# A change to a kernel

A Trainium2 kernel in raw Bass. Each change is traced through the code before it is run; then its result is given, and at the end why.

## The inputs

The reference program's inputs, by name, type and shape:

~~~text
x: float32 [16, 256, 256]
cond_1024: float32 [16, 256]
fside_BxS_0: float32 [16, 256]
mask_BxS_bk0: bool [16, 256]
L0_cond_ada_w: float32 [256, 1536]
L0_cond_ada_b: float32 [1536]
L0_cond_ssm_w1: float32 [256, 256]
L0_cond_ssm_b1: float32 [256]
L0_cond_ssm_w2: float32 [256, 256]
L0_cond_ssm_b2: float32 [256]
L0_cond_ff_w1: float32 [256, 512]
L0_cond_ff_b1: float32 [512]
L0_cond_ff_w2: float32 [512, 256]
L0_cond_ff_b2: float32 [256]
L1_cond_W_mod: float32 [256, 1536]
L1_cond_b_mod: float32 [1536]
L1_cond_W_qkv: float32 [256, 3072]
L1_cond_W_out: float32 [1024, 256]
L1_cond_b_out: float32 [256]
L1_cond_W1: float32 [256, 1024]
L1_cond_b1: float32 [1024]
L1_cond_W2: float32 [1024, 256]
L1_cond_b2: float32 [256]
L2_cond_ada_w: float32 [256, 768]
L2_cond_ada_b: float32 [768]
L2_cond_ssm_w1: float32 [256, 256]
L2_cond_ssm_b1: float32 [256]
L2_cond_ssm_w2: float32 [256, 256]
L2_cond_ssm_b2: float32 [256]
L2_cond_bwd_w1: float32 [256, 256]
L2_cond_bwd_b1: float32 [256]
L2_cond_bwd_w2: float32 [256, 256]
L2_cond_bwd_b2: float32 [256]
L2_cond_ffada_w: float32 [256, 768]
L2_cond_ffada_b: float32 [768]
L2_cond_ff_w1: float32 [256, 512]
L2_cond_ff_b1: float32 [512]
L2_cond_ff_w2: float32 [512, 256]
L2_cond_ff_b2: float32 [256]
L3_cond_Wq: float32 [256, 256]
L3_cond_bq: float32 [256]
L3_cond_Wk: float32 [256, 256]
L3_cond_bk: float32 [256]
L3_cond_Wv: float32 [256, 256]
L3_cond_bv: float32 [256]
L3_cond_W1: float32 [256, 1024]
L3_cond_b1: float32 [1024]
L3_cond_W2: float32 [1024, 256]
L3_cond_b2: float32 [256]
L3_cond_Wc: float32 [512, 1536]
L3_cond_bc: float32 [1536]
L3_cond_ln1_g: float32 [256]
L3_cond_ln1_b: float32 [256]
L3_cond_ln2_g: float32 [256]
L3_cond_ln2_b: float32 [256]
~~~

## The kernel

This version passes the check below. Parts that the changes do not touch are left out, as marked.

~~~python
from contextlib import ExitStack
import concourse.bass as bass
from concourse import mybir
ALU = mybir.AluOpType
ACT = mybir.ActivationFunctionType
F32 = mybir.dt.float32
F32R = mybir.dt.float32r
I32 = mybir.dt.int32
U8 = mybir.dt.uint8
AX_X = mybir.AxisListType.X
P = 128
BATCH, SEQ, D = 16, 256, 256
TPB = SEQ // P
DC = D // P
ROWW = TPB * D
HEADS, DH = 16, 64
# ... lines 17 to 20 left out
GW = GB * SEQ
NPH = 8
# ... lines 23 to 26 left out
def bass_cond_blocks(nc, t, out):
# ... lines 28 to 73 left out
    with ctx:
        def sb(name, shape, dt=F32, scope=ctx):
            return scope.enter_context(nc.sbuf_tensor(name, shape, dt))
# ... lines 77 to 80 left out
        mod = sb("mod", [P, NPH, 2, DC, BATCH])
# ... lines 82 to 110 left out
        aT = [sb(f"aT{k}", [P, DC, SEQ], F32R, att) for k in ("hi", "lo")]
        prob = [sb(f"prob{i}", [P, TPB, SEQ], scope=att) for i in range(2)]
        qk = [[sb(f"qk{k}{i}", [P, 2 * SEQ], F32R, att) for k in ("hi", "lo")] for i in range(2)]
        VP = 4 * DH
        vv = sb("vv", [P, TPB, PAIRS * VP], F32R, att)
        of = sb("of", [P, SEQ], scope=att)
        oc = sb("oc", [P, SEQ], scope=att)
        prob += [sb(f"prob{i}", [P, TPB, SEQ], scope=att) for i in range(2, 4)]
        pt = [[sb(f"pt{k}{i}", [P, 2 * SEQ], F32R, att) for k in ("hi", "lo")] for i in range(4)]
        oT = [[sb(f"oT{k}{i}", [P, SEQ], F32R, att) for k in ("hi", "lo")] for i in range(2)]
# ... lines 121 to 150 left out
        bank = [ctx.enter_context(nc.psum_tensor(f"bank{i}", [P, 512], F32)) for i in range(2)]
# ... lines 152 to 172 left out
        ln_xn = sem("ln_xn"); ln_tp = sem("ln_tp"); ln_nf = sem("ln_nf"); ln_lo = sem("ln_lo"); ln_full = sem("ln_full"); prob_act = sem("prob_act"); pt_half = sem("pt_half")
# ... lines 174 to 177 left out
        o_corr = sem("o_corr"); o_sum = sem("o_sum"); q_scaled = sem("q_scaled")
# ... lines 179 to 182 left out
        pt_lo = sem("pt_lo"); pv_mm = sem("pv_mm"); o_hi = sem("o_hi"); o_lo = sem("o_lo")
        out_mm = sem("out_mm"); ay_taken = sem("ay_taken"); axb_ready = sem("axb_ready")
# ... lines 185 to 188 left out
        def end_prologue(eng, signs=True):
# ... lines 190 to 243 left out
        def weights_hi(dve, p, s):
            if p < NPH:
                views = slice_views(p, s)
                dve.wait_ge(w_loaded, LOAD_BASE[p] + 16 * len(views) * (s + 1))
                if p == L1_ATTN:
                    n = min(max(INNER - s * (3 * INNER // SLICES[p]), 0), 3 * INNER // SLICES[p])
                    if n:
                        st = views[0][1]
                        dve.tensor_scalar(st[:, :, 0:n], st[:, :, 0:n], float(DH) ** -0.5, None, ALU.mult
# ... lines 253 to 257 left out
        def weights_lo(pool, p, s):
            if p < NPH:
                pool.wait_ge(w_hi, SLICE_BASE[p] + s + 1)
                for _, st, hi, lo in slice_views(p, s):
                    last = pool.tensor_tensor(lo, st, hi.bitcast(F32), ALU.subtract)
# ... lines 263 to 282 left out
        def ln_rsqrt(pool, p, b, j, n=1):
            u = p * BATCH + b
            pool.wait_ge(ln_mv, u + n)
            pool.tensor_scalar(vareps[:, j:j + n, :], meanvar[:, j:j + n, :, 1], EPS[p], None, ALU.add).then_inc(ln_ve, n)
            pool.wait_ge(ln_ve, u + n)
            pool.tensor_tensor(rstd[:, j:j + n, :], vareps[:, j:j + n, :], mhalf[:, j:j + n, :], ALU.pow).then_inc(ln_rstd, n)
        def ln_norm(eng, p, b, j):
            u = p * BATCH + b
            eng.wait_ge(ln_rstd, u + 1)
            if not early(u, sets(p, b)):
                eng.wait_ge(ln_tp, u + 1 - sets(p, b))
            for k in range(TPB):
                last = eng.tensor_scalar(xn[j][:, k * D:(k + 1) * D], x[:, bass.ds(b * ROWW + k * D, D)],
                                         meanvar[:, j, k, 0:1], rstd[:, j, k:k + 1], ALU.subtract, ALU.mult)
# ... lines 297 to 308 left out
        def t_bank(p, b, j):
            if p == L1_ATTN:
                return T_BANKS[0] if early(b, 1) else bank[0]
            if p == L1_ATTN + 1 and early(b, GB):
                return PROJ[j]
            return T_BANKS[0] if lone_bank(p, b) else T_BANKS[j]
        def lone_bank(p, b):
            return p == 0 or p == 1 and early(b, 2 * GB)
        def ln_transpose(pe, p, b, j):
            u = p * BATCH + b
            pe.wait_ge(ln_xn, u + 1)
            if not early(u, 1):
                pe.wait_ge(ln_lo, u if p == 0 or p == 1 and early(b, 2 * GB + 1) else u + 1 - sets(p, b))
            if p == 1 and isinstance(b, int) and b == 2 * GB + 1:
                pe.wait_ge(c_done, len(STEPS))
            T = t_bank(p, b, j)
            for c in range(DC):
                for k in range(TPB):
                    last = pe.transpose(T[:, c * SEQ + k * P:c * SEQ + (k + 1) * P],
                                        xn[j][:, k * D + c * P:k * D + (c + 1) * P], ident[:, :])
            last.then_inc(ln_tp, 1)
        def ln_modulate(act, p, b, j, hi, parts=range(DC)):
            u = p * BATCH + b
            T = t_bank(p, b, j)
            act.wait_ge(ln_tp, u + 1)
            if not early(u, sets(p, b)):
                act.wait_ge(ln_lo, u + 1 - sets(p, b))
            for c in parts:
                for dst in (hi[c], T[:, c * SEQ:(c + 1) * SEQ]):
                    last = act.activation(dst, T[:, c * SEQ:(c + 1) * SEQ], ACT.Identity,
                                          scale=mod[:, p, 0, c, bass.ds(b, 1)],
                                          bias=mod[:, p, 1, c, bass.ds(b, 1)])
            if DC - 1 in parts:
                last.then_inc(ln_nf, 1)
        def ln_rest(dve, p, b, j, hi, lo):
            dve.wait_ge(ln_nf, p * BATCH + b + 1)
            dve.tensor_tensor(lo, t_bank(p, b, j)[:, :].rearrange("p (c r) -> p c r", c=DC), hi.bitcast(F32),
                              ALU.subtract).then_inc(ln_lo, 1)
# ... lines 347 to 385 left out
        def cond_step_vector(dve, k):
# ... lines 387 to 392 left out
            if kind == "rows":
# ... lines 394 to 397 left out
                dve.tensor_tensor(crow[:, at:at + w], c_bank(k)[0:BATCH, 0:w], abrow[:, at:at + w], ALU.add
# ... lines 399 to 401 left out
            if L2_SSM in PHASES_OF[m]:
                then(dve.tensor_tensor(b2row[:, 0:D], b2row[:, 0:D], bwdrow[:, :], ALU.add))
            for n, p in enumerate(PHASES_OF[m]):
# ... lines 405 to 408 left out
                else:
                    dve.tensor_tensor(gbrow[:, n * D:(n + 1) * D], ga, own, ALU.mult)
                block3 = p >= L3_ATTN
                j = p - L3_ATTN
                one = gain[:, j, :, :] if block3 else mod[:, p, 0, :, :]
                sh = be[:, j, :, :] if block3 else mod[:, p, 1, :, :]
                dve.tensor_scalar(one, turned[:, n, 0, :, :], 1.0, None, ALU.add)
                last = dve.tensor_copy(sh, turned[:, n, 1, :, :])
                if block3:
                    then(last)
                    for c in range(DC):
                        g, b = (vecs[:, LN_AT[v, j] + c:LN_AT[v, j] + c + 1] for v in "gb")
                        dve.tensor_scalar(mod[:, p, 0, c, :], gain[:, j, c, :], g, None, ALU.mult)
                        last = dve.scalar_tensor_tensor(mod[:, p, 1, c, :], gain[:, j, c, :], b, be[:, j, c, :],
                                                        ALU.mult, ALU.add)
# ... lines 424 to 462 left out
        def ff_hidden(pe, p, g, i, c):
            w1, _ = w_tiles(p)
            n = chunk_no(p, g, c)
            if c == 0:
                pe.wait_ge(ln_lo, p * BATCH + GB * g + GB)
# ... lines 468 to 473 left out
        def ff_activate(act, p, g, i, c):
# ... lines 475 to 480 left out
            for dst in (hh[r], U_BANKS[r]):
                last = act.activation(dst[:, :], U_BANKS[r][:, :], ACTF[p], bias=vecs[:, at:at + 1])
            last.then_inc(h_act, 1)
        def ff_rest(dve, p, g, i, c):
            n, r = chunk_no(p, g, c), ring(p, i, c)
            dve.wait_ge(h_act, n + 1)
            dve.tensor_tensor(hl[r][:, :], U_BANKS[r][:, :], hh[r][:, :].bitcast(F32), ALU.subtract).then_inc(h_lo, 1)
# ... lines 488 to 504 left out
        def ff_take(dve, p, g, i):
            for j in range(GB):
# ... lines 507 to 511 left out
                dve.tensor_tensor(rows_of(upd[:, j, :]), rows_of(Y_BANKS[j][:, :]), gate_row(i, j, half),
                                  ALU.add if half else ALU.mult).then_inc(y_taken, 1)
        def ff_add(pool, p, g):
            for j in range(GB):
                n = GB * (GROUP_BASE[p] + g) + j
                b = GB * g + j
                if p == L3_FF:
                    pool.wait_ge(gated2, n - GB * GROUP_BASE[L3_FF] + 1)
                    pool.tensor_tensor(xs(b), xs(b), act2[:, j, :], ALU.add).then_inc(x_new, 1)
# ... lines 521 to 523 left out
                if p == L2_SSM:
                    pool.tensor_tensor(act2[:, j, :], upd[:, j, :], xb[:, j, :], ALU.add).then_inc(x_tmp, 1)
                else:
                    pool.tensor_tensor(xs(b), upd[:, j, :], xb[:, j, :], ALU.add).then_inc(x_new, 1)
# ... lines 528 to 540 left out
        def ff_gate2(pool, p, g, i):
            for j in range(GB):
                pool.wait_ge(gate_loaded[GB * i + j], gate_count(p, g, i))
                pool.wait_ge(gelu2, GB * g + j + 1)
                pool.tensor_tensor(rows_of(act2[:, j, :]), rows_of(act2[:, j, :]), gate_row(i, j, 0),
                                   ALU.mult).then_inc(gated2, 1)
        def nT_unit(i, j):
            return [m[:, :, j * SEQ:(j + 1) * SEQ] for m in nT[i]]
# ... lines 549 to 554 left out
        def ln_unit(name, eng, p, g, i, j):
# ... lines 556 to 559 left out
            if name == "scalar":
# ... lines 561 to 564 left out
                ln_modulate(eng, p, b, j, [hi[:, c, :] for c in range(DC)])
            if name == "vector":
                ln_rest(eng, p, b, j, hi, lo)
        def head_unit(name, eng, p, b):
            hi, lo = nT_unit(0, b) if p in HID else (m[:, :, :] for m in aT)
            if name == "tensor":
                ln_transpose(eng, p, b, b)
            if name == "scalar":
                ln_modulate(eng, p, b, b, [hi[:, c, :] for c in range(DC)])
            if name == "vector":
                ln_rest(eng, p, b, b, hi, lo)
# ... lines 576 to 586 left out
        def ff_body(name):
            def body(eng, p, g, i, left):
# ... lines 589 to 672 left out
                if name == "gpsimd":
# ... lines 674 to 683 left out
                            weights_lo(eng, p + 1, s)
                    if not last_norms:
                        pool_norms(eng, norms)
                    for s in early_lo if C <= GB else late_lo[:-1]:
                        weights_lo(eng, p + 1, s)
                    if p != L3_FF:
                        for j in range(GB):
                            eng.wait_ge(gate_loaded[GB * i + j], gate_count(p, g, i))
                            if not early(GROUP_BASE[p] + g, 1):
                                eng.wait_ge(x_new, GB * (GROUP_BASE[p] + g))
                            eng.tensor_tensor(rows_of(xb[:, j, :]), rows_of(xs(GB * g + j)), gate_row(i, j, 1),
                                              ALU.add).then_inc(xb_ready, 1)
                    for s in late_lo[-1:]:
                        weights_lo(eng, p + 1, s)
                    if left == 0 and p == L3_FF:
                        ff_gate2(eng, p, g, i)
                    if left == 0 and not goes_on:
                        ff_add(eng, p, g)
                if name == "sync":
                    if g == 0:
                        weights_load(eng, p + 1, 0)
                    for j in range(GB):
                        if not early(GROUP_BASE[p] + g, 2):
                            eng.wait_ge(x_new, GB * (GROUP_BASE[p] + g - 1))
                        if p == 0 and g == 0 and j == 0:
                            eng.wait_ge(c_stored, 16 * STORED[0])
                        eng.dma_start(gates[:, GB * i + j, :],
                                      gate_scratch[p, bass.ds(GB * g + j, 1), :].to_broadcast([P, 2 * D])
                                      ).then_inc(gate_loaded[GB * i + j], 16)
                    for s in loads_of(p, g):
                        weights_load(eng, p + 1, s)
                    if p == 0:
                        cond_sync(eng, g)
                    if p == L3_FF:
                        if prev:
                            x_store(eng, p, g - 1)
                        if left == 0:
                            x_store(eng, p, g)
            return body
        def x_store(sp, p, g):
            for j in range(GB):
                b = GB * g + j
                sp.wait_ge(x_new, GB * (GROUP_BASE[p] + g) + j + 1)
                sp.dma_start(out[bass.ds(b, 1), :, :].rearrange("b (k p) d -> p (b k) d", p=P),
                             xs(b).rearrange("p (k d) -> p k d", k=TPB)).then_inc(x_stored, 16)
        def ff_norms(name, eng, p, g):
            ns = [(p, GB * g + j, j) for j in range(GB)]
            if name == "vector":
                for n in ns:
                    ln_stats(eng, *n)
                for n in ns:
                    ln_norm(eng, *n)
            if name == "gpsimd":
                pool_norms(eng, ns)
        def ff_start(name, eng, p):
            ah = ahead_of(p)
            f = {"tensor": ff_hidden, "scalar": ff_activate, "vector": ff_rest}.get(name)
            if p == 0 and name == "vector":
                eng.wait_ge(x_mid, 16)
            for g in range(ah):
                if g or p == 0:
                    for j in range(GB):
                        ln_unit(name, eng, p, g, g % 2, j)
                ff_norms(name, eng, p, g + 1)
                if f and not (p == L1_ATTN + 1 and name == "tensor"):
                    for c in [g] if ah > 1 else range(LOOK):
                        f(eng, p, 0, 0, c)
        def ff_phase(name, eng, p):
            body = ff_body(name)
            if not chained(p):
                ff_start(name, eng, p)
            if p == 0:
                for g in range(GROUPS):
                    body(eng, p, g, g % 2, GROUPS - 1 - g)
                return
            for g in range(2):
                body(eng, p, g, g, GROUPS - 1 - g)
            for g in range(2, GROUPS - 2):
                body(eng, p, g, g % 2, GROUPS - 1 - g)
            for g in range(GROUPS - 2, GROUPS):
# ... lines 764 to 770 stand in the diff
        NAHEAD = len([j for j, _ in ITEMS if j >= NEXT])
        HALF = DH
        A = L1_ATTN
        def item(own, what):
            i = [w for _, w in ITEMS].index(what)
            return NAHEAD + NPROJ * (own - 1 if ITEMS[i][0] >= NEXT else own) + i
        def items(b, j):
            own = b + 1 if j >= NEXT else b
            return [(own, what) for what in PROJ_AT[j]] if own < BATCH else []
        def v_heads(tile, half):
            cols = vv[:, tile, half * 4 * VP:(half + 1) * 4 * VP].rearrange("p (j w d) -> p j w d", w=4, d=DH)
            return cols[:, :, 0:4:3, :], cols[:, :, 1:3, :]
        def proj_tensor(pe, own, what):
            k = item(own, what)
            ring = PROJ[k % 2]
            (w, _), cols = w_tiles(A), what[1]
            pe.wait_ge(ln_lo, A * BATCH + own + 1)
            if k >= 2:
                pe.wait_ge(proj_lo, k - 1)
            if what[0] == "qk":
                for h in range(2):
                    for c in range(DC):
                        col = h * INNER + cols * P
                        last = split3(pe, ring[:, h * SEQ:(h + 1) * SEQ], [v[:, c, col:col + P] for v in w],
                                      [m[:, c, :] for m in aT], c == 0, c == DC - 1)
            else:
                _, half, tile = what
                col = 2 * INNER + half * 512
                for c in range(DC):
                    last = split3(pe, ring[:, :], [m[:, c, tile * P:(tile + 1) * P] for m in aT],
                                  [v[:, c, col:col + 512] for v in w], c == 0, c == DC - 1)
            last.then_inc(proj_mm, 1)
        def proj_scalar(act, own, what):
            k = item(own, what)
            src = PROJ[k % 2]
            act.wait_ge(proj_mm, k + 1)
            if what[0] == "qk":
                n = PAIRS * own + what[1]
                if n >= 2:
                    act.wait_ge(s_mm, 2 * n - 2)
                act.activation(qk[n % 2][0][:, :], src[:, :], ACT.Copy).then_inc(proj_hi, 1)
            else:
                _, half, tile = what
                if own:
                    act.wait_ge(pv_mm, HEADS * (own - 1) + 8 * (half + 1))
                else:
                    after_ff_values(act, A)
                heads4 = src[:, :].rearrange("p (j h d) -> p j h d", h=2, d=DH)
                act.activation(v_heads(tile, half)[0], heads4, ACT.Copy).then_inc(proj_hi, 1)
        def proj_vector(dve, own, what):
            k = item(own, what)
            src = PROJ[k % 2]
            dve.wait_ge(proj_hi, k + 1)
            if what[0] == "qk":
                hi, lo = qk[(PAIRS * own + what[1]) % 2]
                dve.tensor_tensor(lo[:, :], src[:, :], hi[:, :].bitcast(F32), ALU.subtract).then_inc(proj_lo, 1)
            else:
                _, half, tile = what
                heads4 = src[:, :].rearrange("p (j h d) -> p j h d", h=2, d=DH)
                hi, lo = v_heads(tile, half)
                dve.tensor_tensor(lo, heads4, hi.bitcast(F32), ALU.subtract).then_inc(proj_lo, 1)
        def pair_scores(pe, n):
            own, j = n // PAIRS, n % PAIRS
            hi, lo = qk[n % 2]
            pe.wait_ge(proj_lo, item(own, ("qk", j)) + 1)
            if n:
                pe.wait_ge(exp_ready, 2 * n)
            for q in range(TPB):
                for a, b, first in ((lo, hi, True), (hi, lo, False), (hi, hi, False)):
                    mm = [pe.matmul(SB_[h][:, q * SEQ:(q + 1) * SEQ],
                                    a[h * DH:(h + 1) * DH, q * P:(q + 1) * P],
                                    b[h * DH:(h + 1) * DH, SEQ:2 * SEQ],
                                    start=first, stop=b is hi and not first, skip_group_check=True)
                          for h in range(2)]
            mm[0].then_inc(s_mm, 1)
            mm[1].then_inc(s_mm, 1)
        def of_head(tiles, h):
            return tiles[h // 2 % 2][:, h % 2 * TPB:(h % 2 + 1) * TPB]
        def score_max(dve, n):
            dve.wait_ge(s_mm, 2 * n + 2)
            if n >= 2:
                dve.wait_ge(exp_ready, 2 * n - 2)
            dve.tensor_reduce(nmax[n % 2][:, :], s_banks[:, :, :].rearrange("p h (q k) -> p (h q) k", q=TPB), AX_X, ALU.max,
                              negate=True).then_inc(nmax_ready, 2)
        def score_exp(act, h):
            act.wait_ge(nmax_ready, h - h % 2 + 2)
            if h >= 4:
                act.wait_ge(pt_mm, h - 3)
                act.wait_ge(rinv_ready, h - h % 2 - 2)
            for q in range(TPB):
                last = act.activation(prob[h % 4][:, q, :], SB_[h % 2][:, q * SEQ:(q + 1) * SEQ], ACT.Exp,
                                      bias=of_head(nmax, h)[:, q:q + 1], accum_out=of_head(rsum, h)[:, q:q + 1])
            last.then_inc(exp_ready, 1)
        def prob_inverse(dve, n):
            dve.wait_ge(exp_ready, 2 * n + 2)
            if n >= 2:
                dve.wait_ge(prob_ready, 2 * n - 2)
            dve.reciprocal(rinv[n % 2][:, :], rsum[n % 2][:, :]).then_inc(rinv_ready, 2)
        SHARED = 2
        def weighed(h):
            return h - max(h // 2 - (PERIODS - SHARED), 0)
        def prob_weigh_act(act, h):
            act.wait_ge(rinv_ready, h - h % 2 + 2)
            for q in range(TPB):
                last = act.activation(prob[h % 4][:, q, :], prob[h % 4][:, q, :], ACT.Copy, scale=of_head(rinv, h)[:, q:q + 1])
            last.then_inc(prob_act, 1)
        def prob_weigh(pool, h):
            pool.wait_ge(rinv_ready, h - h % 2 + 2)
            for q in range(TPB):
                last = pool.tensor_scalar(prob[h % 4][:, q, :], prob[h % 4][:, q, :], of_head(rinv, h)[:, q:q + 1], None, ALU.mult)
            last.then_inc(prob_ready, 1)
        def pair_transpose(pe, n, turn):
            if n == 0:
                pe.wait_ge(y_taken, GB * GROUP_BASE[A])
            if turn == 0:
                pe.wait_ge(prob_ready, weighed(2 * n + 2))
                if n >= PERIODS - SHARED:
                    pe.wait_ge(prob_act, n - (PERIODS - SHARED) + 1)
                if n:
                    pe.wait_ge(pt_lo, 2 * n)
            else:
                pe.wait_ge(pt_half, 2 * n + 2)
            for c in range(TPB):
                for q in range(TPB):
                    both = []
                    for h in range(2):
                        r = (h + turn) % 2
                        rows = slice(r * HALF, (r + 1) * HALF)
                        at = c * SEQ + q * P + r * HALF
                        both.append(pe.transpose(PTB[h][:, at:at + HALF],
                                                 prob[(2 * n + h) % 4][rows, q, c * P:(c + 1) * P], ident[rows, rows]))
            for ins in both:
                ins.then_inc(pt_mm if turn else pt_half, 1)
        def pt_read(act, h):
            act.wait_ge(pt_mm, h - h % 2 + 2)
            if h >= 4:
                act.wait_ge(pv_mm, h - 3)
            act.activation(pt[h % 4][0][:, :], PTB[h % 2][:, :], ACT.Copy).then_inc(pt_hi, 1)
        def pt_rest(dve, h):
            dve.wait_ge(pt_hi, h + 1)
            dve.tensor_tensor(pt[h % 4][1][:, :], PTB[h % 2][:, :], pt[h % 4][0][:, :].bitcast(F32), ALU.subtract).then_inc(pt_lo, 1)
        def head_values(pe, own, h):
            H = HEADS * own + h
            pe.wait_ge(pt_lo, H + 1)
            pe.wait_ge(proj_lo, item(own, ("v", h // 8, 1)) + 1)
            if h % 2 == 0 and H:
                pe.wait_ge(o_sum, H)
            for c in range(TPB):
                for m in (1, 0):
                    last = pe.matmul(OB[:, h % 2 * SEQ:(h % 2 + 1) * SEQ], vv[:, c, h * P:(h + 1) * P],
                                     pt[h % 4][m][:, c * SEQ:(c + 1) * SEQ],
                                     start=c == 0 and m == 1, stop=c == TPB - 1 and m == 0, skip_group_check=True)
            last.then_inc(pv_mm, 1)
        def o_halves(j):
            main, rest = slice(j * DH, (j + 1) * DH), slice((1 - j) * DH, (2 - j) * DH)
            return main, rest, slice(j * SEQ, (j + 1) * SEQ)
        def o_read(act, pair):
            act.wait_ge(pv_mm, 2 * pair + 2)
            if pair:
                act.wait_ge(o_sum, 2 * pair)
# ... lines 931 to 947 stand in the diff
                               ALU.subtract).then_inc(o_lo, 1)
        def out_project(pe, pair, j, b):
            _, w2 = w_tiles(A)
            pe.wait_ge(o_lo, pair + 1)
            if j == 0 and not early(b, 1):
                pe.wait_ge(ay_taken, b)
            for r in range(TPB):
                last = split3(pe, YB[:, r * D:(r + 1) * D], [m[:, r * P:(r + 1) * P] for m in oT[j % 2]],
                              [w[:, j, :] for w in w2], j == 0 and r == 0, j == PAIRS - 1)
            last.then_inc(out_mm, 1)
        def res_vector(dve, p, b, src, done, count, n):
            dve.wait_ge(done, count)
            dve.wait_ge(agate_loaded[n % 2], 16 * (n // 2 + 1))
            if n:
                dve.wait_ge(ax_new, n)
            row = agate[n % 2][:, 0:D].unsqueeze(1).to_broadcast([P, TPB, D])
            dve.tensor_tensor(aupd[:, :].rearrange("p (k d) -> p k d", k=TPB),
                              src[:, :].rearrange("p (k d) -> p k d", k=TPB), row, ALU.mult
                              ).then_inc(ay_taken, 1)
        def res_gpsimd(pool, b, n):
            pool.wait_ge(agate_loaded[n % 2], 16 * (n // 2 + 1))
            if n:
                pool.wait_ge(ax_new, n)
            row = agate[n % 2][:, D:2 * D].unsqueeze(1).to_broadcast([P, TPB, D])
            pool.tensor_tensor(axb[:, :].rearrange("p (k d) -> p k d", k=TPB),
                               xs(b).rearrange("p (k d) -> p k d", k=TPB), row, ALU.add
                               ).then_inc(axb_ready, 1)
        def res_add(pool, b, n):
            pool.wait_ge(axb_ready, n + 1)
            pool.wait_ge(ay_taken, n + 1)
            pool.tensor_tensor(xs(b), aupd[:, :], axb[:, :], ALU.add).then_inc(ax_new, 1)
        def gate_load(sp, p, b, n):
            if n >= 2:
                sp.wait_ge(ax_new, n - 1)
# ... lines 982 to 1007 stand in the diff
                head_values(pe, n // PAIRS, 2 * (n % PAIRS) + h)
        def out_pair(pe, n):
            out_project(pe, n, n % PAIRS, n // PAIRS)
        def mh_tensor(pe, b, j):
            n = PAIRS * b + j
            pair_transpose(pe, n, 0)
            if n + 2 < PERIODS:
                pair_scores(pe, n + 2)
            pair_transpose(pe, n, 1)
            for it in items(b, j):
                proj_tensor(pe, *it)
            if j == NEXT - 1 and b + 1 < BATCH:
                pe.wait_ge(proj_lo, item(b, ("v", 1, 1)) + 1)
                ln_transpose(pe, A, b + 1, 0)
            if b == BATCH - 1 and j == PAIRS - 3:
                pe.wait_ge(proj_lo, NPROJ * BATCH)
                for k in range(GB):
                    head_unit("tensor", pe, A + 1, k)
            if n >= 3:
                out_pair(pe, n - 3)
            if n == PERIODS - 1:
                pe.wait_ge(w_lo, SLICE_BASE[A + 2])
                ff_hidden(pe, A + 1, 0, 0, 0)
            if n:
                values_pair(pe, n - 1)
            if n == PERIODS - 1:
                out_pair(pe, n - 2)
                values_pair(pe, n)
                ff_hidden(pe, A + 1, 0, 0, 1)
                out_pair(pe, n - 1)
                out_pair(pe, n)
        def mh_scalar(act, b, j):
# ... lines 1040 to 1045 stand in the diff
                pt_read(act, 2 * n + h)
            if n + 2 < PERIODS:
# ... lines 1048 to 1054 stand in the diff
                proj_scalar(act, *it)
            if b == BATCH - 1 and j in (PAIRS - 3, PAIRS - 2):
# ... lines 1057 to 1078 stand in the diff
                if j == 1:
                    ln_stats(dve, A, b + 1, 0)
                if j == 2:
                    ln_norm(dve, A, b + 1, 0)
            if j == NEXT:
                weights_hi(dve, A + 1, b)
            if b == BATCH - 1 and j == NEXT - 1:
                head_norms("vector", dve, A + 1)
            if b == BATCH - 1 and j == PAIRS - 2:
                dve.wait_ge(pt_mm, HEADS * BATCH - 2)
# ... lines 1089 to 1109 stand in the diff
                weights_lo(pool, A + 1, b)
            if j == NEXT + 1:
                res_gpsimd(pool, b, b)
            if n == PERIODS - 1:
                o_rest(pool, n - 1, (n - 1) % 2)
                o_rest(pool, n, n % 2)
                res_add(pool, b, b)
        def mh_sync(sp, b, j):
            if j:
                return
            weights_load(sp, A + 1, b)
# ... lines 1121 to 1127 stand in the diff
            def head_pair(n):
                if name == "vector":
                    score_max(eng, n)
                if name == "scalar":
                    for h in (2 * n, 2 * n + 1):
                        score_exp(eng, h)
            f(eng, 0, ("qk", 0))
            f(eng, 0, ("qk", 1))
            if name == "tensor":
                pair_scores(eng, 0)
            head_pair(0)
            f(eng, 0, ("v", 0, 0))
            f(eng, 0, ("qk", 2))
            if name == "tensor":
                pair_scores(eng, 1)
# ... lines 1143 to 1148 stand in the diff
            for b in range(BATCH):
                for j in range(PAIRS):
                    body(eng, b, j)
        QB, KB, VB, S1, O1, PT1 = bank[0], bank[1], bank[2], bank[3], bank[5], bank[4]
        S6 = L3_ATTN
        SCALE1 = float(D) ** -0.5
        H0 = HEADS * BATCH
        qk1, kk1 = qk
        vv1 = [[vv[:, k, i * ROWW:(i + 1) * ROWW] for k in range(2)] for i in range(2)]
        a1 = [[m[:, :, :] for m in aT],
              [vv[:, k, 2 * ROWW:3 * ROWW].rearrange("p (c r) -> p c r", c=DC) for k in range(2)]]
        def sh_exp(act, b):
            n = H0 + b
            act.wait_ge(nmax_ready, n + 1)
            act.wait_ge(pt_mm, n - 1)
            act.wait_ge(rinv_ready, n - 1)
            for q in range(TPB):
                last = act.activation(prob[2][:, q, :], S1[:, q * SEQ:(q + 1) * SEQ], ACT.Exp, scale=SCALE1,
                                      bias=nmax[0][:, q:q + 1], accum_out=rsum[0][:, q:q + 1])
            last.then_inc(exp_ready, 1)
        def sh_transpose(pe, b):
            n = H0 + b
            pe.wait_ge(prob_ready, weighed(H0) + b + 1)
            pe.wait_ge(prob_ready1, b + 1)
            if b == 0:
                pe.wait_ge(y_taken, GB * GROUP_BASE[S6])
            pe.wait_ge(pt_lo, n)
            for c in range(TPB):
                for q in range(TPB):
                    last = pe.transpose(PT1[:, c * SEQ + q * P:c * SEQ + (q + 1) * P],
                                        prob[2][:, q, c * P:(c + 1) * P], ident[:, :])
            last.then_inc(pt_mm, 1)
        def sh_pt_read(act, b):
            n = H0 + b
            act.wait_ge(pt_mm, n + 1)
            act.wait_ge(pv_mm, n - 1)
            act.activation(pt[0][0][:, :], PT1[:, :], ACT.Copy).then_inc(pt_hi, 1)
        def sh_pt_rest(dve, b):
            dve.wait_ge(pt_hi, H0 + b + 1)
            dve.tensor_tensor(pt[0][1][:, :], PT1[:, :], pt[0][0][:, :].bitcast(F32), ALU.subtract).then_inc(pt_lo, 1)
        def sh_max(dve, b):
            n = H0 + b
            dve.wait_ge(s_mm, n + 1)
            dve.tensor_reduce(smax[0][:, :], S1[:, :].rearrange("p (q k) -> p q k", q=TPB), AX_X,
                              ALU.max).then_inc(max_ready, 1)
            dve.wait_ge(max_ready, b + 1)
            dve.wait_ge(exp_ready, n - 1)
            dve.tensor_scalar(nmax[0][:, 0:TPB], smax[0][:, :], -SCALE1, None, ALU.mult).then_inc(nmax_ready, 1)
        def sh_scale(dve, b):
            dve.wait_ge(exp_ready, H0 + b + 1)
            dve.wait_ge(prob_ready, weighed(H0) + b - 1)
            if b >= 2:
                dve.wait_ge(prob_ready1, b - 1)
            dve.reciprocal(rinv[0][:, 0:TPB], rsum[0][:, 0:TPB]).then_inc(rinv_ready, 1)
            dve.wait_ge(rinv_ready, H0 + b + 1)
            dve.tensor_scalar(prob[2][:, 0, :], prob[2][:, 0, :], rinv[0][:, 0:1], None, ALU.mult).then_inc(prob_ready, 1)
        def sh_scale1(act, b):
            act.wait_ge(rinv_ready, H0 + b + 1)
            act.activation(prob[2][:, 1, :], prob[2][:, 1, :], ACT.Copy, scale=rinv[0][:, 1:2]).then_inc(prob_ready1, 1)
        def sh_qk(pe, b, j, which):
            (w, _) = w_tiles(S6)
            pe.wait_ge(ln_lo, S6 * BATCH + b + 1)
            B, lo, s = ((QB, q_lo, b_q), (KB, k_lo, b_k))[which]
            if not early(b, 1):
                pe.wait_ge(lo, b)
            for m in range(DC):
                for c in range(DC):
                    col = which * D + m * P
                    last = split3(pe, B[:, m * SEQ:(m + 1) * SEQ], [v[:, c, col:col + P] for v in w],
                                  [a[:, c, :] for a in a1[j]], c == 0, c == DC - 1)
            last.then_inc(s, 1)
        def sh_v(pe, b, j):
            (w, _) = w_tiles(S6)
            if b:
                pe.wait_ge(v_lo, b)
            for r in range(TPB):
                for c in range(DC):
                    last = split3(pe, VB[:, r * D:(r + 1) * D], [a[:, c, r * P:(r + 1) * P] for a in a1[j]],
                                  [v[:, c, 2 * D:3 * D] for v in w], c == 0, c == DC - 1)
            last.then_inc(b_v, 1)
        def sh_scores(pe, b):
            pe.wait_ge(q_lo, b + 1)
            pe.wait_ge(k_lo, b + 1)
            pe.wait_ge(exp_ready, H0 + b)
            for q in range(TPB):
                for c in range(DC):
                    last = split3(pe, S1[:, q * SEQ:(q + 1) * SEQ],
                                  [m[:, c * SEQ + q * P:c * SEQ + (q + 1) * P] for m in qk1],
                                  [m[:, c * SEQ:(c + 1) * SEQ] for m in kk1], c == 0, c == DC - 1)
            last.then_inc(s_mm, 1)
        def sh_values(pe, b, j):
# ... lines 1240 to 1242 left out
            for q in range(TPB):
                for c in range(TPB):
                    last = split3(pe, O1[:, q * D:(q + 1) * D],
                                  [m[:, c * SEQ + q * P:c * SEQ + (q + 1) * P] for m in pt[0]],
# ... lines 1247 to 1249 left out
        def sh_qk_hi(act, b):
            for B, dst, mm, hi, _, at in QK_OF:
                act.wait_ge(mm, b + 1)
                act.wait_ge(s_mm, H0 + b)
                for m in range(DC):
                    n = BIAS_AT[S6] + at + m
                    l = act.activation(dst[0][:, m * SEQ:(m + 1) * SEQ], B[:, m * SEQ:(m + 1) * SEQ],
                                       ACT.Identity, bias=vecs[:, n:n + 1])
                l.then_inc(hi, 1)
        def sh_qk_lo(dve, b):
            for B, dst, _, hi, lo, at in QK_OF:
                dve.wait_ge(hi, b + 1)
                for m in range(DC):
                    n = BIAS_AT[S6] + at + m
                    cols = slice(m * SEQ, (m + 1) * SEQ)
                    l = dve.scalar_tensor_tensor(dst[1][:, cols], B[:, cols], vecs[:, n:n + 1],
                                                 dst[0][:, cols].bitcast(F32), ALU.add, ALU.subtract)
                l.then_inc(lo, 1)
        def sh_v_hi(act, b, j):
# ... lines 1269 to 1272 left out
            act.activation(vv1[j][0], VB[:, :], ACT.Copy).then_inc(v_hi, 1)
        def sh_v_lo(dve, b, j):
            dve.wait_ge(v_hi, b + 1)
            dve.tensor_tensor(vv1[j][1], VB[:, :], vv1[j][0].bitcast(F32), ALU.subtract).then_inc(v_lo, 1)
        def sh_ln(name, eng, b, j):
# ... lines 1278 to 1284 left out
            if name == "scalar":
                if not early(b, 2):
                    eng.wait_ge(b_v, b - 1)
                ln_modulate(eng, S6, b, j, [a1[j][0][:, c, :] for c in range(DC)])
            if name == "vector":
                ln_rest(eng, S6, b, j, *a1[j])
# ... lines 1291 to 1483 left out
def kernel(**inputs):
# ... lines 1485 to 1494 left out
    out = nc.dram_tensor("out", (BATCH, SEQ, D), F32, kind="ExternalOutput").ap()
# ... lines 1496 to 1498 left out
~~~

## The check

Each version is built for the chip and then run in the instruction-level simulator with its race detector on. The run must end, and the outputs must be finite and agree with the reference within bounds. A version can fail by a data race, a semaphore race, a deadlock, NaN or inf, wrong values, a read of memory that it has not written, or a refusal by the build. The simulator fills memory that was never written with NaN and refuses most reads of bytes that still belong to an earlier tile.

## Change 1, to the kernel above

~~~diff
--- before.py
+++ after.py
@@ -764,7 +764,7 @@
                 body(eng, p, g, g % 2, GROUPS - 1 - g)
         PROJ, SB_, PTB, OB, YB = bank[0:2], bank[2:4], bank[4:6], bank[7], bank[6]
         PROJ_AT = [[("qk", 4)], [("qk", 5), ("v", 1, 0)], [("qk", 6), ("v", 1, 1)], [("qk", 7)],
-                   [("qk", 0)], [("qk", 1), ("v", 0, 0)], [("qk", 2), ("v", 0, 1)], [("qk", 3)]]
+                   [("qk", 0)], [("qk", 1), ("v", 0, 0)], [("qk", 2)], [("qk", 3), ("v", 0, 1)]]
         NEXT = 4
         ITEMS = [(j, what) for j in range(PAIRS) for what in PROJ_AT[j]]
         NPROJ = len(ITEMS)
@@ -931,17 +931,18 @@
             for j in range(2):
                 main, rest, cols = o_halves(j)
                 act.activation(oc[main, :], OB[rest, cols], ACT.Copy).then_inc(o_corr, 1)
-        def o_add(dve, pair, i):
+        def o_add(dve, pair):
             if pair:
                 dve.wait_ge(o_lo, pair)
             for j in range(2):
                 main, _, cols = o_halves(j)
                 dve.wait_ge(o_corr, 2 * pair + 2)
                 dve.tensor_tensor(of[main, :], OB[main, cols], oc[main, :], ALU.add).then_inc(o_sum, 1)
-            dve.wait_ge(o_sum, 2 * pair + 2)
+        def o_round(act, pair, i):
+            act.wait_ge(o_sum, 2 * pair + 2)
             if pair >= 2:
-                dve.wait_ge(out_mm, pair - 1)
-            dve.tensor_copy(oT[i][0][:, :], of[:, :]).then_inc(o_hi, 1)
+                act.wait_ge(out_mm, pair - 1)
+            act.activation(oT[i][0][:, :], of[:, :], ACT.Copy).then_inc(o_hi, 1)
         def o_rest(pool, pair, i):
             pool.wait_ge(o_hi, pair + 1)
             pool.tensor_tensor(oT[i][1][:, :], of[:, :], oT[i][0][:, :].bitcast(F32),
@@ -982,26 +983,8 @@
             sp.dma_start(agate[n % 2][:, :], gate_scratch[p, bass.ds(b, 1), :].to_broadcast([P, 2 * D])
                          ).then_inc(agate_loaded[n % 2], 16)
         aT_hi = [aT[0][:, c, :] for c in range(DC)]
-        def rows_scalar(act, b):
-            u = A * BATCH + b
-            T = t_bank(A, b, 0)
-            act.wait_ge(ln_tp, u + 1)
-            act.wait_ge(ln_lo, u)
-            for c in range(DC):
-                last = act.activation(aT_hi[c], T[:, c * SEQ:(c + 1) * SEQ], ACT.Identity,
-                                      scale=mod[:, A, 0, c, b:b + 1], bias=mod[:, A, 1, c, b:b + 1])
-            last.then_inc(ln_nf, 1)
         def rows_vector(dve, b):
-            u = A * BATCH + b
-            T = t_bank(A, b, 0)
-            dve.wait_ge(ln_nf, u + 1)
-            for c in range(DC):
-                cols = T[:, c * SEQ:(c + 1) * SEQ]
-                last = dve.tensor_scalar(cols, cols, mod[:, A, 0, c, b:b + 1], mod[:, A, 1, c, b:b + 1], ALU.mult, ALU.add)
-            last.then_inc(ln_full, 1)
-            dve.wait_ge(ln_full, b)
-            dve.tensor_tensor(aT[1][:, :, :], T[:, :].rearrange("p (c r) -> p c r", c=DC),
-                              aT[0][:, :, :].bitcast(F32), ALU.subtract).then_inc(ln_lo, 1)
+            ln_rest(dve, A, b, 0, aT[0][:, :, :], aT[1][:, :, :])
         PERIODS = PAIRS * BATCH
         def values_pair(pe, n):
             for h in range(2):
@@ -1040,6 +1023,7 @@
             n = PAIRS * b + j
             if n >= 2:
                 o_read(act, n - 2)
+                o_round(act, n - 2, n % 2)
             if PERIODS > n + 1 >= PERIODS - SHARED:
                 prob_weigh_act(act, 2 * n + 3)
             for h in range(2):
@@ -1048,7 +1032,7 @@
                 score_exp(act, 2 * n + 4)
             if j == NEXT - 1 and b + 1 < BATCH:
                 act.wait_ge(proj_mm, item(b, ("qk", PAIRS - 1)) + 1)
-                rows_scalar(act, b + 1)
+                ln_modulate(act, A, b + 1, 0, aT_hi)
             if n + 2 < PERIODS:
                 score_exp(act, 2 * n + 5)
             for it in items(b, j):
@@ -1057,22 +1041,23 @@
                 act.wait_ge(proj_mm, NPROJ * BATCH)
                 head_unit("scalar", act, A + 1, j - (PAIRS - 3))
             if n == PERIODS - 1:
-                o_read(act, n - 1)
-                o_read(act, n)
+                for k in (n - 1, n):
+                    o_read(act, k)
+                    o_round(act, k, k % 2)
         def mh_vector(dve, b, j):
             n = PAIRS * b + j
-            if n + 1 < PERIODS:
-                prob_inverse(dve, n + 1)
+            if n >= 2:
+                o_add(dve, n - 2)
             if j == 3 and b:
                 res_vector(dve, A, b - 1, YB, out_mm, PAIRS * b, b - 1)
             if n + 2 < PERIODS:
                 score_max(dve, n + 2)
-            if n >= 2:
-                o_add(dve, n - 2, n % 2)
             for h in range(2):
                 pt_rest(dve, 2 * n + h)
             if j == NEXT - 1 and b + 1 < BATCH:
                 rows_vector(dve, b + 1)
+            if n + 2 < PERIODS:
+                prob_inverse(dve, n + 2)
             for it in items(b, j):
                 proj_vector(dve, *it)
             if b + 1 < BATCH:
@@ -1089,21 +1074,21 @@
                 for k in range(GB):
                     head_unit("vector", dve, A + 1, k)
             if n == PERIODS - 1:
-                o_add(dve, n - 1, (n - 1) % 2)
-                o_add(dve, n, n % 2)
+                o_add(dve, n - 1)
+                o_add(dve, n)
                 res_vector(dve, A, b, YB, out_mm, PAIRS * b + PAIRS, b)
         def mh_gpsimd(pool, b, j):
             n = PAIRS * b + j
-            if n + 1 < PERIODS:
-                prob_weigh(pool, 2 * n + 2)
+            if n >= 2:
+                o_rest(pool, n - 2, n % 2)
             if j == 2 and b + 1 < BATCH:
                 ln_rsqrt(pool, A, b + 1, 0)
             if b == BATCH - 1 and j == NEXT - 1:
                 head_norms("gpsimd", pool, A + 1)
-            if n + 1 < PERIODS - SHARED:
-                prob_weigh(pool, 2 * n + 3)
-            if n >= 2:
-                o_rest(pool, n - 2, n % 2)
+            if n + 2 < PERIODS:
+                prob_weigh(pool, 2 * n + 4)
+            if n + 2 < PERIODS - SHARED:
+                prob_weigh(pool, 2 * n + 5)
             if j == 3 and b:
                 res_add(pool, b - 1, b - 1)
             if j == NEXT:
@@ -1121,7 +1106,7 @@
             gate_load(sp, A, b, b)
         def mh_start(name, eng):
             if name == "gpsimd":
-                for h in range(2):
+                for h in range(4):
                     prob_weigh(eng, h)
                 return
             f = {"tensor": proj_tensor, "scalar": proj_scalar, "vector": proj_vector}[name]
@@ -1143,6 +1128,8 @@
             if name == "vector":
                 prob_inverse(eng, 0)
             head_pair(1)
+            if name == "vector":
+                prob_inverse(eng, 1)
             f(eng, 0, ("v", 0, 1))
             f(eng, 0, ("qk", 3))
         def mh_phase(eng, body):
~~~

### Trace

1. The hunks, in order.
- `PROJ_AT`: `("v", 0, 1)` moves from j=6 to j=7, after `("qk", 3)`. This renumbers `ITEMS`, hence `item()`, the banks `PROJ[k % 2]`, and the waits on `proj_mm`, `proj_hi` and `proj_lo`.
- `o_add` loses its copy into `oT[i][0]`. A new `o_round` on ScalarE does it, with `o_sum`, `out_mm` and `o_hi`.
- `rows_scalar` is removed and `rows_vector` becomes `ln_rest`. `ln_full` loses its use here. `bank[0]`, `aT`, `ln_nf` and `ln_lo` are touched.
- `mh_scalar`: `o_round` follows `o_read`, `ln_modulate` replaces `rows_scalar`, and the tail loops over both pairs.
- `mh_vector`: `o_add` moves to the front, and `prob_inverse` becomes n+2, after `rows_vector`.
- `mh_gpsimd`: `o_rest` moves to the front, and `prob_weigh` moves to heads 2n+4 and 2n+5.
- `mh_start`: GpSimd weighs four heads, and VectorE adds `prob_inverse(eng, 1)` after `head_pair(1)`.

2. Item numbers after the change. `ITEMS` is qk4(0), qk5(1), v10(2), qk6(3), v11(4), qk7(5), qk0(6), qk1(7), v00(8), qk2(9), qk3(10), v01(11). So `NPROJ`=12 and `NAHEAD`=6. For own=0 the entries with j>=4 give k = 6 - 12 + i: qk0=0, qk1=1, v00=2, qk2=3, qk3=4, v01=5. Then qk4 of own 0 is 6+0+0=6. Before the change v01 was 4 and qk3 was 5.

3. Does the start code issue in that order? It runs qk0, qk1, v00, qk2, then the unchanged context lines `f(eng, 0, ("v", 0, 1))` and `f(eng, 0, ("qk", 3))`. So k runs 0,1,2,3,5,4, and the fifth and sixth issues are swapped against their numbers. In the loop, j=7 takes its items from `ITEMS`, so later batches agree with their numbers.

4. Does the swap hang the start?
- PE, v01: k=5, `PROJ[1]`, `pe.wait_ge(proj_lo, k - 1)` = 4, met by the first four items. `proj_mm` becomes 5.
- PE, qk3: k=4, `PROJ[0]`, waits `proj_lo`>=3. `proj_mm` becomes 6.
- ScalarE, v01: waits `proj_mm`>=6, which qk3's matmuls supply. `proj_hi` becomes 5.
- ScalarE, qk3: `proj_mm`>=5 and `s_mm`>=4, the latter given by scores 0 and 1. `proj_hi` becomes 6.
- VectorE, v01: `dve.wait_ge(proj_hi, k + 1)` = 6, met. `proj_lo` becomes 5.
- VectorE, qk3: `proj_hi`>=5. `proj_lo` becomes 6.
No cycle arises, and each bank's previous occupant has been read by then.

5. What of the next user of `PROJ[0]`? That is qk4 of own 0, k=6, from `items(0, 0)` in `mh_tensor(pe, 0, 0)`. It waits `proj_lo`>=5. Value 5 is posted by v01, the fifth issued, which read `PROJ[1]`. The occupant of `PROJ[0]` is qk3, whose last reader is `dve.tensor_tensor(lo[:, :], src[:, :], hi...)`, posting value 6. The wait therefore covers the wrong read.

6. Does another wait on PE order qk4 after that VectorE read? PE after its start work:
- `pair_transpose(0, 0)`: `y_taken`, and `prob_ready`>=2. GpSimd's first two weighs need `rinv_ready`>=2, from `prob_inverse(eng, 0)`, which precedes v01 and qk3 on VectorE.
- `pair_scores(2)`: `proj_lo`>=4 and `exp_ready`>=4. The exps of heads 2 and 3 belong to `head_pair(1)`, ahead of v01 and qk3 on ScalarE, and depend on `score_max(1)`.
- `pair_transpose(0, 1)`: `pt_half`>=2, PE's own increments.
- qk4: `ln_lo` for own 0, long met, and `proj_lo`>=5.
None depends on an instruction after qk3's subtract in the VectorE queue. The ScalarE copy of qk3 is ordered, since v01's subtract waited `proj_hi`>=6. The VectorE subtract is not.

7. So PE may write all 512 columns of `bank[0]` while VectorE is still reading that bank on the same partitions. The Trainium skill's PSUM page says a TensorE write and a VectorE read of one bank and quadrant at once is a collision that the hardware does not arbitrate, and that the bank needs a semaphore guard. No guard covers this pair. An overwrite would also spoil the low part of qk3.

8. A second effect is that `pair_scores(3)` waits `proj_lo`>=item(qk3)+1=5, also met by v01. There `exp_ready`>=6 needs `nmax_ready` from `score_max(2)`, which stands behind qk3's subtract on VectorE. That is a later, indirect order, but step 5's write comes before it on PE.

9. `o_round`: it writes `oT[i][0]` (F32R in SBUF) by a ScalarE Copy from `of`, legal operands. `act.wait_ge(o_sum, 2 * pair + 2)` covers both halves of `of`. For pair>=2 `out_mm`>=pair-1 covers the reader of the same `oT` slot, pair-2. `o_add` waits `o_lo`>=pair before rewriting `of`; `o_lo` follows `o_hi`, so the ScalarE read is ordered too. This closes.

10. Period n=10 for a cycle. VectorE starts with `o_add(8)`, needing `o_corr`>=18 from `o_read(8)`, which needs `pv_mm`>=18 from `values_pair(8)` in PE period 9. `o_round(8)` then needs `o_sum`>=18 and `out_mm`>=7, and `out_pair(6)` ran in PE period 9. PE's transpose of pair 10 needs `prob_ready`>=22 and `pt_lo`>=20; GpSimd weighed heads 20 and 21 in its period 8, after `prob_inverse(10)` in VectorE period 8. No cycle.

11. Probability slots: `prob_inverse(n)` waits `prob_ready`>=2n-2 before overwriting `rinv[n % 2]`. At n=127 that is 252, and `weighed(252)`=252, so it is reachable. `prob_weigh(2n+5)` runs for n+2<126, while ScalarE takes heads 253 and 255 at n=125 and 126. The partition of heads is complete.

12. `ln_modulate(act, A, b + 1, 0, aT_hi)` uses `bank[0]` for b+1>=1 and rewrites T in place before `ln_nf`, and `ln_rest` waits `ln_nf`. Its `ln_lo` wait depends on `sets`, which is left out, so no finding rests on it. In `bank[0]`, qk7 of own b has k = 6+12b+5, odd, so it uses `PROJ[1]`; the transpose waits for v11, the last even item before it, as intended.

13. Forecast: the start order disagrees with the new item numbers, and qk4's matmuls into `PROJ[0]` are ordered behind v01's subtract but not behind qk3's. It occurs in the first period on every build, before the loop proper matters. No hang or build refusal was found ahead of it. An unordered PSUM write against a read is the expected first report; wrong values would follow only if it went unreported.

Verdict before the run: it fails with a data race (chance of passing: 4 in 100).

### Result

The version failed with a data race.

~~~text
PsumBankConflict: PSUM bank conflict (core 0): PE WRITE(bank0) and the earlier DVE READ(bank0) both use PSUM bank 0, partitions 0-31, and nothing orders them: the earlier instruction is DVE instruction #409 and engine PE is only synchronized with DVE instructions through #408.
Prior Instruction I-23599 : DVE TensorTensor wait:S[proj_hi]>=5 out=[dt.float32r@qklo1_set:[[512, 128], [1, 512]]] in=[dt.float32@bank0_set:[[512, 128], [1, 512]], dt.float32@qkhi1_set:[[512, 128], [1, 512]]] op=AluOpType.subtract  update:S[proj_lo]++1
Current Instruction I-8046 :  PE Matmult wait:S[proj_lo]>=5 out=[dt.float32@bank0_set:[[512, 128], [1, 256]]] in=[dt.float32r@aThi_set:[[512, 128], [1, 256]], dt.float32r@WAlo_set+512:[[8192, 128], [1, 128]]] start_tensor_calc=True stop_tensor_calc=False tile_size=(128, 128) tile_position=(0, 0) 
~~~

## Trying a fix

Step 5 found it. DVE instruction #409, I-23599, is qk3's subtract: it reads bank0 and writes `qklo1`. I-8046 is qk4's first matmul, whose `proj_lo`>=5 is met by v01, leaving PE synchronized only through #408. The start needs the order of the new `PROJ_AT`.

~~~diff
--- before.py
+++ after.py
@@ -1131,6 +1131,6 @@
             if name == "vector":
                 prob_inverse(eng, 1)
+            f(eng, 0, ("qk", 3))
             f(eng, 0, ("v", 0, 1))
-            f(eng, 0, ("qk", 3))
         def mh_phase(eng, body):
             for b in range(BATCH):
~~~

With qk3 as item 4 issued fifth and v01 as item 5 issued sixth, `proj_lo`>=5 means that qk3's subtract is done. It then covers both qk4's write to bank0 and `pair_scores(3)`. ScalarE's qk3 needs `s_mm`>=4, already supplied by scores 0 and 1, so no cycle arises. No count or space changes. The remaining risk is a second fault in the moved `o_round` or `ln_modulate`, whose wait through `sets` is left out. Chance of passing: 87 in 100.

The patched version passed the check.

The run confirms that, with qk3 issued before v01, the race is gone and no fault elsewhere stops the check; the patched version was not run on a chip. The patch cures the fault by restoring agreement between counts and items. It adds no wait and keeps every line of the change; v01 is merely issued after qk3 at the start. The printed code shows no other place to mend.

## Why change 1 failed

The deciding rule comes from the code: `pe.wait_ge(proj_lo, k - 1)` covers item k-2, the bank's previous item, only if that item's subtract is among the first k-1 on VectorE; issuing the items in number order ensures this. Before the change v01 was 4 and qk3 was 5, so the old start order matched.

A chip is exposed too: the Trainium skill's PSUM page says the hardware does not arbitrate such an overlap, raises `PSUM_COLLISION` and can return wrong data.

The trace in hindsight. The forecast was right. Steps 5 and 6 decided it, and both hold. Step 3 says that the loop takes its items from `ITEMS`; `items` reads `PROJ_AT[j]`, from which `ITEMS` is built in the same order, so its conclusion stands.

At least two places rest on left-out lines: step 12 says so of `sets`, and step 4's "No cycle arises" passes over `after_ff_values`, whose body is not printed.

The failing run stopped at the race, so it does not settle steps 9 to 12. The patched version keeps those parts of the change and passed in the simulator, which fits their finding no fault. The trace named no independent second fault.

To carry over. When a change reorders a list from which item numbers, ring slots and counting waits are derived, check that every hand-written prologue still issues the items in the new order, or that each counting wait still covers the item it guards, because a wait on a count names an item only through issue order.
